# A change to a kernel

A Trainium2 kernel in raw Bass. Each change is traced through the code before it is run; then its result is given, and at the end why.

## The inputs

From the reference program:

~~~python
kernel_name = 'mk_seq_postln_d4_jaxref_r8_dfb3c9'
~~~

The reference program's inputs, by name, type and shape:

~~~text
L0_attn_x: float32 [8, 256, 128]
L0_attn_ln1_g: float32 [128]
L0_attn_ln1_b: float32 [128]
L0_attn_in_proj_w: float32 [256, 128]
L0_attn_conv_x_w: float32 [128, 1, 4]
L0_attn_conv_x_b: float32 [128]
L0_attn_conv_z_w: float32 [128, 1, 4]
L0_attn_conv_z_b: float32 [128]
L0_attn_x_proj_w: float32 [40, 128]
L0_attn_dt_proj_w: float32 [128, 8]
L0_attn_dt_proj_b: float32 [128]
L0_attn_A_log: float32 [128, 16]
L0_attn_Dp: float32 [128]
L0_attn_out_proj_w: float32 [128, 256]
L0_attn_ln2_g: float32 [128]
L0_attn_ln2_b: float32 [128]
L0_attn_mlp_w1: float32 [512, 128]
L0_attn_mlp_b1: float32 [512]
L0_attn_mlp_w2: float32 [128, 512]
L0_attn_mlp_b2: float32 [128]
L0_ffn_w_ln1: float32 [128]
L0_ffn_w_ln2: float32 [128]
L0_ffn_W_kvd: float32 [128, 32]
L0_ffn_W_qd: float32 [128, 32]
L0_ffn_W_ku: float32 [32, 64]
L0_ffn_W_qu: float32 [32, 64]
L0_ffn_W_vu: float32 [32, 128]
L0_ffn_W_ropeq: float32 [32, 64]
L0_ffn_W_ropek: float32 [128, 64]
L0_ffn_W_o: float32 [128, 128]
L0_ffn_Wg_s: float32 [128, 128]
L0_ffn_Wu_s: float32 [128, 128]
L0_ffn_Wd_s: float32 [128, 128]
L0_ffn_Wg_r: float32 [7, 128, 128]
L0_ffn_Wu_r: float32 [7, 128, 128]
L0_ffn_Wd_r: float32 [7, 128, 128]
L0_ffn_W_router: float32 [128, 7]
L0_ffn_routing_bias: float32 [7]
L1_attn_Wq: float32 [256, 128]
L1_attn_Wk: float32 [256, 128]
L1_attn_Wv: float32 [256, 128]
L1_attn_Wo: float32 [128, 256]
L1_ffn_w1: float32 [512, 128]
L1_ffn_b1: float32 [512]
L1_ffn_w2: float32 [128, 512]
L1_ffn_b2: float32 [128]
L2_attn_Wkqv: float32 [16, 128, 264]
L2_attn_bkqv: float32 [16, 264]
L2_attn_Wp: float32 [128, 128]
L2_attn_bp: float32 [128]
L2_ffn_router_w: float32 [8, 128]
L2_ffn_w1: float32 [8, 256, 128]
L2_ffn_b1: float32 [8, 256]
L2_ffn_w2: float32 [8, 128, 256]
L2_ffn_b2: float32 [8, 128]
L3_attn_W_attn: float32 [3072, 128]
L3_attn_b_attn: float32 [3072]
L3_attn_W_proj: float32 [128, 1024]
L3_attn_b_proj: float32 [128]
L3_ffn_gate_w: float32 [8, 128]
L3_ffn_wg: float32 [8, 128, 176]
L3_ffn_wu: float32 [8, 128, 176]
L3_ffn_wd: float32 [8, 176, 128]
L3_ffn_swg: float32 [128, 352]
L3_ffn_swu: float32 [128, 352]
L3_ffn_swd: float32 [352, 128]
~~~

## The kernel

This version passes the check below. Parts that the changes do not touch are left out, as marked.

~~~python
from contextlib import ExitStack
import numpy as np
import concourse.bass as bass
from concourse import mybir
F32 = mybir.dt.float32
BF16 = mybir.dt.bfloat16
ALU = mybir.AluOpType
ACT = mybir.ActivationFunctionType
AX = mybir.AxisListType
NB, T, D = 8, 256, 128
NC, NT = 4, 16
CH = 512
# ... lines 13 to 18 stand in the diff
    [("lng", 1), ("lnb", 1), ("cxb", 1), ("czb", 1), ("dtb", 1), ("dp", 1), ("ln2g", 1), ("ln2b", 1),
# ... lines 20 to 26 stand in the diff
    [("rt", 8), ("w1", 2048), ("b1", 16), ("w2", 2048), ("b2", 128)],
    [("wq", 1024), ("wk", 1024), ("wv", 1024), ("bq", 8), ("bk", 8), ("bv", 8), ("wp", 1024), ("bp", 128)],
    [("rt", 8), ("wg", 1792), ("wu", 1792), ("wd", 1792)],
]
WMAX = max(sum(n for _, n in w) for w in WEIGHTS) + 32
# ... lines 32 to 38 stand in the diff
LANES = 3
ROUTED = (1, 5, 7)
LANE = {0: 0, 1: 1, 2: 2, 3: 2}
PREP = -1
def places(entries):
    at, out = 0, {}
    for name, n in entries:
        out[name] = (at, n)
# ... lines 47 to 76 stand in the diff
    "0.y": {"b": (1, 2, 1)}, "0.m": {"T": (3, 4, 1)}, "0.h": {"b": (0, 1, 1)},
    "0.o": {"b": (0, 1, 1)},
    "1.n": {"T": (0, 1, 1)}, "1.kq": {"b": (0, 1, 1), "c": (0, 1, 1)}, "1.v": {"b": (0, 1, 1)},
# ... lines 80 to 113 left out
EMITS = {
    "0.n": {"ve": (0, 1), "rstd": (1, 1), "z0": (2, 1)}, "0.m": {"ve": (0, 1), "rstd": (1, 1), "z": (2, 1)},
    "0.e": {"ve": (0, 1), "rstd": (1, 1), "inv": (2, 1), "z": (3, 1)}, "1.r": {"x1": (0, 1)},
    "1.m": {"ve": (0, 1), "rstd": (1, 1), "inv": (2, 1), "z": (3, 1)},
    "f": {"ve": (0, 1), "rstd": (1, 1), "z": (2, 1)}, "g": {"ve": (0, 1), "rstd": (1, 1), "zg": (2, 1)},
# ... lines 119 to 125 stand in the diff
    "4.x": {"x4": (0, 1)}, "6.x": {"x6": (0, 1)}, "6.a": {"bq8": (0, 1)},
    "5.r": {"rt_v": (1, 1), "rt_a": (2, 1), "rt_w": (3, 1)}, "7.r": {"rt_v": (1, 1), "rt_a": (2, 1), "rt_w": (3, 1)}, "1.gw": {"gw": (0, 1)}, "5.gw": {"gw": (0, 1)},
    "7.gw": {"gw": (0, 1)}, "6.b": {"bias": (0, 1)},
}
KINDS = sorted({k for e in EMITS.values() for k in e} | {"km_a", "km_v", "dA"})
def emits(name, n):
# ... lines 132 to 135 left out
    return EMITS.get(name, {})
def parts_of(name, n):
    t = PARTS[name]
# ... lines 139 to 144 stand in the diff
    out = []
    def add(name, n=0, *needs):
        out.append((name, n, needs))
# ... lines 148 to 293 left out
AHEAD = {
# ... lines 295 to 299 left out
URGENT = {
# ... lines 301 to 309 left out
    ("6.v", 0): 32.00, ("6.v", 1): -67.00, ("7.dn", 1): 180.00, ("7.up", 0): 13.00, ("7.up", 1): -26.00, ("7.wt", 3):
    45.00}
HASTE = {
# ... lines 313 to 318 stand in the diff
    def __init__(self, i, free, full, done):
        self.i, self.free, self.full, self.done = i, free, full, done
# ... lines 321 to 323 left out
        self.parts, self.at = parts_of(name, n), 0
        self.open, self.tail, self.since, self.behind = 0, 0.0, LANDS.get((name, c), 0.0), []
def order_of_steps():
    steps, all_steps = {}, []
    for tasks in TASKS:
        before = None
        for s, c in tasks:
            mine = []
# ... lines 332 to 355 left out
    def tail(x):
# ... lines 357 to 366 left out
    for x in all_steps:
        if x not in done_tails:
            tail(x)
    order = {g: [] for g in "PAVGD"}
    free = dict.fromkeys("PAVGD", 0.0)
# ... lines 372 to 378 stand in the diff
    for x in all_steps:
# ... lines 380 to 385 left out
    while left:
        best = None
        for g in "PAVGD":
            for r, x in ready[g]:
                t = max(r, free[g])
                k = len(opened(x))
                if k > len(banks):
# ... lines 393 to 401 stand in the diff
        for h in x.parts[x.at][0]:
            ready[h].remove((r, x))
        x.parts[x.at] = g, x.parts[x.at][1 if g == x.parts[x.at][0][0] else 2]
# ... lines 405 to 410 stand in the diff
            full[i] += fulls
            uses[role, x.name, x.c, x.n if x.name != "f" else x.s] = Use(i, done[i], full[i], done[i] + gives)
            done[i] += gives
# ... lines 414 to 420 stand in the diff
        x.at += 1
        if x.at < len(x.parts):
            offer(end + HOP[g], x)
# ... lines 424 to 431 left out
def count_results(order):
    counts, total = {}, dict.fromkeys(KINDS, 0)
    for g in "PAVG":
        for name, s, c, n, p in order[g]:
            mine = [k for k, part in enumerate(parts_of(name, n)) if g in part[0]]
# ... lines 437 to 441 left out
def unit_of(s, u):
    return (u % 2, u // 2) if s == 4 else (u // 4, u % 4)
# ... lines 444 to 447 left out
    def wait_ge(self, sem, n):
        if n > self.seen.get(id(sem), 0):
            self.seen[id(sem)] = n
            self.e.wait_ge(sem, n)
# ... lines 452 to 457 left out
    def last(self):
        return self.sem, self.n
ROOM = 10912
def network(nc, x, ws, cf, cb, rep, rws, out):
    with ExitStack() as ctx:
# ... lines 463 to 468 left out
        bank = [ctx.enter_context(nc.psum_tensor(f"bank{i}", [128, 512], F32)) for i in range(8)]
        full = [sem(f"full{i}") for i in range(8)]
        done = [sem(f"done{i}") for i in range(8)]
        has = {k: sem("has_" + k) for k in KINDS}
# ... lines 473 to 476 left out
        d_ew, d_er = [sem(f"d_ew{c}") for c in range(NC)], [sem(f"d_er{c}") for c in range(NC)]
# ... lines 478 to 495 left out
        def cst(name, rows=128):
            a, n = cmap[name]
            return CF[0:rows, a:a + n]
# ... lines 499 to 501 left out
        def wt(s, name, lo=0, hi=128):
            a, n = wmaps[s][name]
            a += W_AT.get(s, 0)
            return W[W_IN[s]][lo:hi, a:a + n]
# ... lines 506 to 533 left out
        def s1(c, k):
            return ar(c, k * 512, 512)
# ... lines 536 to 544 left out
        def tiles_of(s, c, g):
            px, k = pexp(s, c, g // 3), g % 3
            at = [j * 384 + 256 for j in range(4)] if k == 2 else [(2 * k + j) * 384 + i * 128 for j in range(2) for i in range(2)]
# ... lines 548 to 552 left out
        def small(s, c, u):
            return ar(c, M_AT[s] + (u % 2) * 32, 32)
        def vz(s, c):
            return ar(c, 4608 if s == 1 else 0, 2080)
        def yt(s, c):
            return s1(c, 8) if s == 1 else ar(c, 2080, 512)
        def hidden(s, c, n):
            k = n % HIDDEN[s]
# ... lines 561 to 570 stand in the diff
        def spread(s, c):
# ... lines 572 to 580 left out
        def s3(c, k):
            return ar(c, k * 512, 512)
        def q4(c, i):
            return ar(c, 2720 + (i % 5) * 512, 512)
        def row4(c):
            return ar(c, 2656, 64)
# ... lines 587 to 605 left out
        def u(role, name, c, n=0):
            return uses[role, name, c, n]
        def filled(x):
            return full[x.i], x.full
        def free(x):
            return done[x.i], x.free
        def emptied(x):
            return done[x.i], x.done
        def after(kind, name, c, n=0, less=0):
# ... lines 615 to 653 left out
        def _(e):
# ... lines 655 to 658 left out
            def load_w(s):
                n, at = ws[s].shape[1], W_AT.get(s, 0)
# ... lines 661 to 676 left out
            for name, s, c, n, _ in order["D"]:
                if name == "0.wr":
                    on.wait_ge(*after("du", "0.du", c))
                    e.dma_start(rep[c], step0(c, 1)).then_inc(d_wr[c], 16)
                elif name == "0.rp":
                    g = group0(n)
                    on.wait_ge(d_wr[c], 16)
                    if n >= STATES:
                        y = uses["Y", "0.ac", c, 0]
                        on.wait_ge(full[y.i], y.full - 3 + (n - STATES) // 4)
# ... lines 687 to 695 stand in the diff
                    on.wait_ge(d_ew[c], 16 * (ROUTED.index(s) + 1))
                    if s == 1:
                        on.wait_ge(*filled(u("b", "1.rt", c)))
                    e.dma_start(to[:, 0:E * 512], w[0:E, :].rearrange("e t -> (e t)").unsqueeze(0).to_broadcast([128, E * 512])
                                ).then_inc(d_er[c], 16)
                    if s == 7:
                        w2 = w.rearrange("(m i) t -> i m t", i=2)
                        for i in range(2):
                            e.dma_start(to[48 * i:48 * i + 48, 4096:6144].rearrange("p (m t) -> p m t", m=4),
                                        w2[i].unsqueeze(0).to_broadcast([48, 4, 512])).then_inc(d_er[c], 16)
                        ones = cf[0, cmap["one"][0]:cmap["one"][0] + 128]
                        e.dma_start(to[96:128, 4096:6144].rearrange("p (m t) -> p m t", m=16),
                                    ones.unsqueeze(0).unsqueeze(0).to_broadcast([32, 16, 128])).then_inc(d_er[c], 16)
# ... lines 709 to 718 left out
        def _(e):
            on = Waits(e)
            def mm(o, lhsT, rhs, start=True, stop=True):
                return e.matmul(o, lhsT, rhs, start=start, stop=stop, skip_group_check=True)
# ... lines 723 to 734 left out
            def zeros(k):
                for _ in range(k):
                    mm(bank[7][:, 0:256], bias[:, 0:128], bias[:, 0:256])
# ... lines 738 to 741 left out
            for name, s, c, n, p in order["P"]:
# ... lines 743 to 900 left out
                elif name in ("1.pv", "4.pv"):
                    bb, m = unit_of(s, n)
# ... lines 903 to 912 left out
                elif name == "6.pv":
# ... lines 914 to 916 left out
                    for k in range(3):
                        on.wait_ge(*emptied(u("T", "6.tr", c, n * 3 + k)))
# ... lines 919 to 924 left out
                elif name == "1.wo":
                    b, ps = first(name, c)
                    on.wait_ge(*emptied(uses["Y", "1.pv", c, 0]))
                    for j in range(4):
                        js = slice(j * 128, (j + 1) * 128)
                        ins = mm(ps[:, js], yt(1, c)[:, js], wt(1, "wo"))
# ... lines 931 to 949 stand in the diff
                    for (b, ps), w in ((first(name, c, n), "wg"), (second(name, c, n), "wu")):
                        mm(ps[:, :], wt(s, w)[:, n * 128:(n + 1) * 128], xt).then_inc(full[b.i], 1)
                elif name in ("1.dn", "5.dn", "7.dn"):
                    o, h = uses["out", name, c, 0], hidden(s, c, n)
                    on.wait_ge(*free(o))
                    if n < SHARED[s]:
                        on.wait_ge(*emptied(u("c", f"{s}.up", c, n)))
                    else:
                        on.wait_ge(*after("gw", f"{s}.gw", c, n))
# ... lines 959 to 964 left out
                elif name == "5.bb":
                    o = uses["out", "5.dn", c, 0]
# ... lines 967 to 973 stand in the diff
                    b, ps = first(name, c, n)
                    mm(ps[:, :], lhs, wt(2, "wqkv")[:, 0:512]).then_inc(full[b.i], 1)
                    b2, ps2 = second(name, c, n)
                    mm(ps2[:, 0:256], lhs, wt(2, "wqkv")[:, 512:768]).then_inc(full[b2.i], 1)
                elif name == "2.u":
                    b = u("T", name, c, n)
                    on.wait_ge(*free(b))
                    on.wait_ge(*after("pn2", "2.t", c, n))
                    transposes(b, four(wk2(c, n)[:, 512:1024]))
                elif name == "2.h":
                    bb, h = n // 4, n % 4
                    b = u("S", name, c, n)
                    ps = bank[b.i]
                    on.wait_ge(*free(b))
# ... lines 988 to 993 left out
                elif name == "2.o":
                    bb, h = n // 4, n % 4
# ... lines 996 to 1132 left out
        def _(e):
# ... lines 1134 to 1143 left out
            def evict(b, o, a):
                on.wait_ge(*filled(b))
                act(o, a, ACT.Copy).then_inc(done[b.i], 1)
# ... lines 1147 to 1156 left out
            for name, s, c, n, p in order["A"]:
# ... lines 1158 to 1258 left out
                elif name in ("1.ex", "4.ex", "6.ex"):
                    unit, h = n // 2, n % 2
                    nm, px = small(s, c, unit), pexp(s, c, unit)
                    if s == 4:
                        on.wait_ge(*after("nm", name, c, n))
                    for j in (2 * h, 2 * h + 1):
                        on.wait_ge(*emptied(u(f"S{j}", "1.sc", c, unit) if s == 1 else u(f"S{j % 2}", name, c, n)))
                        if unit >= 2:
                            on.wait_ge(*after("rec", f"{s}.nm", c, n - 4))
# ... lines 1268 to 1271 left out
                    ins.then_inc(has["ex"], 1)
# ... lines 1273 to 1277 left out
                elif name in ("1.tr", "4.tr", "6.tr"):
                    b = u("T", name, c, n)
                    if n >= THIRDS[s]:
                        on.wait_ge(*summed(s, c, (n - THIRDS[s]) // 3))
# ... lines 1282 to 1292 stand in the diff
                        on.wait_ge(*shared_out(s, c, n - HIDDEN[s]))
                    on.wait_ge(*filled(b))
                    act(hidden(s, c, n), bank[b.i][:, :], ACT.Silu).then_inc(done[b.i], 1)
                elif name == "2.t":
                    b, b2 = u("b", name, c, n), u("c", name, c, n)
# ... lines 1298 to 1313 left out
                elif name == "3.h":
                    b = u("b", name, c, n)
                    on.wait_ge(*filled(b))
                    act(s3(c, n), bank[b.i][:, :], ACT.Gelu, bias=wt(3, "b1")[:, n:n + 1]).then_inc(done[b.i], 1)
# ... lines 1318 to 1320 left out
                elif name == "4.qk":
                    b, h = u("b", name, c, n), n % 4 * 4 + n // 4
                    if n >= 5:
                        on.wait_ge(*filled(u("S1", "4.ex", c, last_reader(n - 5))))
                    on.wait_ge(*emptied(u("b", "4.a", PREP)))
                    on.wait_ge(*filled(b))
# ... lines 1327 to 1333 stand in the diff
                        b = u("bc"[f], name, c, n)
                        if n >= HIDDEN[5]:
# ... lines 1336 to 1343 left out
                elif name == "6.qk":
                    b, m = u("c", name, c, n), unit_of(6, n)[1]
                    if n >= 2:
                        on.wait_ge(*filled(u("S1", "6.ex", c, 2 * n - 3)))
# ... lines 1348 to 1359 left out
        def _(e):
            on, own = Waits(e), Own(v_own)
            def tt(o, a, b, op):
                return e.tensor_tensor(o, a, b, op)
            def ts(o, a, s1_, s2_, op0, op1=None):
                return e.tensor_scalar(o, a, s1_, s2_, op0, op1) if op1 is not None else e.tensor_scalar(o, a, s1_, None, op0)
            def stt(o, a, s, b, op0, op1):
                return e.scalar_tensor_tensor(out=o, in0=a, scalar=s, in1=b, op0=op0, op1=op1)
            def reduce(o, a, op, negate=False):
                return e.tensor_reduce(o, a, AX.X, op, negate=negate)
# ... lines 1370 to 1386 left out
            def rms_norm(c, src):
# ... lines 1388 to 1393 left out
                tt(st(c, 32, 4).rearrange("p (j t) -> p j t", t=1), q3, mv[:, :, 1:2], ALU.add).then_inc(has["ve"], 1)
            def rms_inverse(name, c):
# ... lines 1396 to 1398 left out
                e.reciprocal(st(c, 52, 4), st(c, 48, 4)).then_inc(has["inv"], 1)
            def layer_apply(name, c, s, src, o):
                on.wait_ge(*after("rstd", name, c, s))
                for j in range(4):
                    js = slice(j * 128, (j + 1) * 128)
                    ins = ts(o[:, js], src[:, js], st(c, 24 + 2 * j, 1), st(c, 40 + j, 1), ALU.subtract, ALU.mult)
# ... lines 1405 to 1435 stand in the diff
                if name != "0.n":
# ... lines 1437 to 1547 left out
                elif name == "1.kq":
                    b, b2 = u("b", name, c, n), u("c", name, c, n)
# ... lines 1550 to 1561 left out
                elif name in ("1.ex", "4.ex", "6.ex"):
                    unit, h = n // 2, n % 2
                    bb, m = unit_of(s, unit)
                    nm, px, bias = small(s, c, unit), pexp(s, c, unit), sc6(c, bb, 0) if s == 6 else cstb("mask")
                    if unit >= 2:
                        on.wait_ge(*filled(u("T", f"{s}.tr", c, unit * 3 - 6 + h)))
                        on.wait_ge(*filled(u("T", f"{s}.tr", c, unit * 3 - 4)))
                        on.wait_ge(*after("pn", f"{s}.nm", c, n - 4))
                    if s == 6:
                        on.wait_ge(*after("bias", "6.b", c, bb))
                    else:
                        on.wait_ge(d_cb, 16)
                    for j in (2 * h, 2 * h + 1):
                        b = u(f"S{j}", "1.sc", c, unit) if s == 1 else u(f"S{j % 2}", name, c, n)
                        on.wait_ge(*filled(b))
                        e.tensor_tensor_reduce(px[:, j * 384:j * 384 + 128], bank[b.i][:, 0:128], bias[:, 0:128], -1.0,
# ... lines 1578 to 1592 stand in the diff
                    on.wait_ge(*after("ex", f"{s}.ex", c, n))
                    e.reciprocal(nm[:, 24 + 4 * h:28 + 4 * h], nm[:, 16 + 4 * h:20 + 4 * h]).then_inc(has["rec"], 1)
                elif name in ("1.tr", "4.tr", "6.tr"):
# ... lines 1596 to 1617 left out
                elif name == "1.wo":
# ... lines 1619 to 1621 left out
                    tt(s1(c, 3), bank[b.i][:, :], rows(1, c), ALU.add).then_inc(done[b.i], 1)
                elif name == "1.m" and p == 0:
                    on.wait_ge(*emptied(u("b", "1.wo", c)))
                    rms_norm(c, s1(c, 3))
                elif name == "1.m":
                    b = u("T", name, c)
                    on.wait_ge(*filled(b))
# ... lines 1629 to 1649 stand in the diff
                    on.wait_ge(*emptied(b))
                    on.wait_ge(*filled(b2))
                    tt(h, bank[b2.i][:, :], h, ALU.mult).then_inc(done[b2.i], 1)
# ... lines 1653 to 1658 left out
                elif name == "2.t" and p == 0:
                    b, wk = u("b", name, c, n), wk2(c, n)
                    ex, px = wk[:, 0:512], wk[:, 512:1024]
# ... lines 1662 to 1665 left out
                elif name == "2.t" and p == 1:
                    sq, sm = wk2(c, n)[:, 1024:1536], wk2(c, n)[:, 1536:1568]
                    on.wait_ge(*after("sq", name, c, n))
                    reduce(sm[:, 0:8], sq.rearrange("p (h d) -> p h d", d=64), ALU.add).then_inc(has["ss"], 1)
                elif name == "2.t":
                    px, sm = wk2(c, n)[:, 512:1024], wk2(c, n)[:, 1536:1568]
# ... lines 1672 to 1743 left out
                elif name == "4.qk":
                    b, h = u("b", name, c, n), n % 4 * 4 + n // 4
                    if n >= 5:
                        on.wait_ge(*filled(u("S1", "4.ex", c, last_reader(n - 5))))
                    on.wait_ge(*emptied(u("b", "4.a", PREP)))
                    on.wait_ge(*filled(b))
                    ts(q4(c, n), bank[b.i][:, :], SCALE4, pre[:, 32 + h:33 + h], ALU.mult, ALU.add).then_inc(done[b.i], 1)
# ... lines 1751 to 1756 left out
                elif name == "5.r" and p == 0:
                    b, sm = u("b", name, c), s3(c, 0)
                    lg, wt_ = sm[:, 0:32], sm[:, 32:64]
                    on.wait_ge(*filled(b))
# ... lines 1761 to 1777 stand in the diff
                    on.wait_ge(*filled(b))
                    e.tensor_copy(lg, bank[b.i][:, 0:32]).then_inc(done[b.i], 1)
                    on.wait_ge(*emptied(b))
                    on.wait_ge(*own.last())
                    own(reduce(sm[:, 128:132], v3(lg), ALU.max))
                    on.wait_ge(*own.last())
# ... lines 1784 to 1803 stand in the diff
                    ts(head0(c, 0), bank[b.i][:, :], wt(6, "bq")[:, 0:1], 0.125, ALU.add, ALU.mult).then_inc(done[b.i], 1)
                elif name == "6.s" and p == 0:
                    b = u("S", name, c, n)
                    on.wait_ge(*filled(b))
                    stt(sc6(c, n, 0), bank[b.i][:, 0:384], 0.0, cst("relum"), ALU.max, ALU.mult).then_inc(done[b.i], 1)
                elif name == "6.s":
                    b2 = u("C", name, c, n)
                    on.wait_ge(*filled(b2))
                    stt(sc6(c, n, 1), bank[b2.i][:, 0:384], -1.0, cst("outm"), ALU.mult, ALU.add).then_inc(done[b2.i], 1)
                elif name == "6.m":
                    r, bb = n // 2, n % 2
                    R, N, m8 = sc6(c, bb, 0), sc6(c, bb, 1), sc6(c, bb, 2, 16)
# ... lines 1816 to 1818 left out
                    parts = ((slice(0, 128), m8[:, 0:8]), (slice(128, 384), m8[:, 8:16]))
# ... lines 1820 to 1829 left out
                elif name == "6.b":
                    R, N = sc6(c, n, 0), sc6(c, n, 1)
# ... lines 1832 to 1853 left out
        def _(e):
# ... lines 1855 to 1858 left out
            for name, s, c, n, p in order["G"]:
# ... lines 1860 to 1889 left out
                    e.tensor_tensor(h, h, w, ALU.mult).then_inc(has["gw"], 1)
# ... lines 1891 to 1907 left out
                    e.tensor_tensor(d, d, s1(c, 5 + n), ALU.add).then_inc(has["kq"], 1)
# ... lines 1909 to 1920 left out
                elif name == "2.t":
                    wk = wk2(c, n)
                    on.wait_ge(*after("ss", name, c, n))
                    e.tensor_tensor(wk[:, 1544:1552], wk[:, 1536:1544], cst("mhalf")[:, 8:16], ALU.pow).then_inc(has["nr"], 1)
                elif name in ("1.vz", "4.vz"):
# ... lines 1926 to 1931 stand in the diff
                    rec = small(s, c, unit)[:, 24 + 4 * h:28 + 4 * h].rearrange("p (j t) -> p j t", t=2)
                    on.wait_ge(*after("rec", name, c, n))
                    e.tensor_tensor(px[:, :, 0:128], px[:, :, 0:128], rec[:, :, 0:1].to_broadcast([128, 2, 128]), ALU.mult)
# ... lines 1935 to 1946 left out
def lay_out(i):
    g = lambda p: (lambda n: np.asarray(i[p + n]))
    out = []
    L = g("L0_attn_")
# ... lines 1951 to 1958 left out
    L = g("L0_ffn_")
    def heads(a, at, rot=False):
# ... lines 1961 to 1966 left out
    kq = np.zeros((128, 128), np.float32)
# ... lines 1968 to 1975 left out
    qrr[32:64] = heads(L("W_ropeq"), 4, True)
    cat = lambda a, b: np.concatenate([b, a.transpose(1, 0, 2).reshape(128, -1)], 1)
# ... lines 1978 to 1984 stand in the diff
    L = g("L1_ffn_")
    out.append({"w1": fold(L("w1"), 4), "w2": L("w2"), "b1": cols(L("b1")), "b2": row(L("b2"))})
    L = g("L2_attn_")
    W, B = L("Wkqv"), L("bkqv")
    flat_ = lambda a: a.transpose(1, 0, 2).reshape(128, -1)
    turn = lambda a: a.transpose(2, 0, 1).reshape(128, -1)
# ... lines 1991 to 1993 left out
    L = g("L2_ffn_")
    out.append({"rt": L("router_w").T, "w1": L("w1").transpose(2, 0, 1).reshape(128, -1), "b1": cols(L("b1")),
                "w2": L("w2").reshape(8, 128, 2, 128).transpose(3, 0, 2, 1).reshape(128, -1), "b2": wide(L("b2"))})
    L = g("L3_attn_")
# ... lines 1998 to 2001 left out
    L = g("L3_ffn_")
    def up(a, sh):
        first = np.zeros((128, 256), np.float32)
        first[:, 0:224] = sh[:, 128:352]
        tail = np.zeros((128, 4, 128), np.float32)
# ... lines 2007 to 2015 left out
        packed.append(np.ascontiguousarray(np.concatenate([d[n] for n, _ in entries], 1)))
    return packed
def constants():
# ... lines 2019 to 2028 left out
    sc = np.float32(1.0 / np.sqrt(np.float32(8.0)))
    low = (p < q).astype(np.float32)
    tri = (p <= q).astype(np.float32)
    relum = np.concatenate([(q < p) & (q != 0), (q != 0) & (p >= 0), q < p], 1).astype(np.float32)
# ... lines 2033 to 2042 stand in the diff
    cf = np.concatenate([d[n] for n, _ in CONSTS], 1).astype(np.float32)
    m = np.where(q > p, NEG, 0.0)
# ... lines 2045 to 2048 left out
def kernel(**inputs):
# ... lines 2050 to 2062 left out
    rws = nc.dram_tensor("rws", (len(ROUTED) * NC, 8, CH), F32).ap()
# ... lines 2064 to 2066 left out
~~~

## The check

Each version is built for the chip and then run in the instruction-level simulator with its race detector on. The run must end, and the outputs must be finite and agree with the reference within bounds. A version can fail by a data race, a semaphore race, a deadlock, NaN or inf, wrong values, a read of memory that it has not written, or a refusal by the build. The simulator fills memory that was never written with NaN and refuses most reads of bytes that still belong to an earlier tile. The race detector takes semaphore waits and drains, with what follows from them, as order. Queue order serves between TensorE's matmuls and transposes, except in the row-tile case below; on another engine it does not order a compute instruction's write after an earlier compute instruction's read, whatever the distance. It also counts as data races, when nothing orders them, two engines on one PSUM bank and 32-partition quadrant, reads included; two matmuls from different row tiles of one tiling mode into one bank and quadrant; and two Pool instructions in which different Q7 cores both read or both write the same 16 partitions, the cores being counted from each operand's start partition. A wait on an engine's compute instruction covers its earlier compute instructions. Most reads of SBUF or PSUM bytes last written under another tensor's name are refused, padding included.

## Change 1, to the kernel above

~~~diff
--- before.py
+++ after.py
@@ -13,6 +13,7 @@
 NEG = -1.0e30
 OUTSIDE = -3.0e38
 TAKEN = -3.3e38
+ABSENT = -1.0e30
 BUDGET = 51 - 1
 ROUNDS = (BUDGET + 7) // 8
 WEIGHTS = [
@@ -20,7 +21,7 @@
      ("alog", 16), ("win", 256), ("xbc", 256), ("xdt", 128), ("dtw", 128),
      ("tap", 1024), ("sel", 512), ("wout", 256), ("w1", 512), ("b1", 4), ("w2", 512), ("b2", 128)],
     [("ln1", 1), ("ln2", 1), ("lat", 128), ("kq", 128), ("kr", 128), ("krr", 128), ("qr", 128), ("wv", 128),
-     ("wo", 128), ("rt", 7), ("rb", 28), ("wg", 1024), ("wu", 1024), ("wd", 1024)],
+     ("wo", 128), ("rt", 8), ("rb", 32), ("wg", 1024), ("wu", 1024), ("wd", 1024)],
     [("wqkv", 768), ("wo", 256)],
     [("w1", 512), ("w2", 512), ("b1", 4), ("b2", 128)],
     [("wk", 2048), ("wq", 2048), ("wv", 128), ("bk", 16), ("bq", 16), ("bv", 1), ("wp", 128), ("bp", 128)],
@@ -32,7 +33,7 @@
 W_AT = {3: WMAX - 1160, 2: WMAX}
 W_IN = {0: 0, 4: 0, 6: 0, 1: 1, 2: 1, 3: 1, 5: 1, 7: 1}
 CONSTS = [("ident", 128), ("mhalf", 20), ("one", 128), ("rows8", 128), ("cosk", 256), ("sink", 256), ("cosq", 256), ("sinq", 256), ("low", 128),
-          ("stm", 384), ("relum", 384), ("outm", 384), ("offd", 384), ("early", 64), ("hm", 4)]
+          ("stm", 384), ("relum", 384), ("outm", 384), ("offd", 384), ("hm", 4)]
 FIRST = 148
 FIRST0 = 1816
 CONSTB = [("mask", 384)]
@@ -47,30 +48,32 @@
         at += n
     return out, at
 PARTS = {
-    "0.a": "V.16 A.10 V.08", "0.n": "V1.43 G1.02 V1.50 P.95 A.70", "0.rb": "P.86", "0.in": "P3.54 A.67", "0.w": "V1.16",
-    "0.bc": "P1.77 A.51", "0.wr": "D1.3", "0.rp": "D1.5", "0.da": ("P1.48 A.74", "A.67"),
-    "0.dt": "P1.05 A2.35 V.43", "0.ln": "A.63", "0.dr": "V2.10", "0.du": "V1.40", "0.f": "P.48 A.28", "0.st": "V1.90", "0.db": "G1.27", "0.ac": "P1.50",
-    "0.y": "V.66 P2.35 V.60", "0.m": "V1.65 G1.21 A1.62 P.59 A.72", "0.h": "P1.04 A.62", "0.o": "P3.72 V.72",
-    "0.e": "V1.72 G1.65 V.85 A1.61", "1.r": "A1.61", "1.n": "P.51 A.61", "1.vz": "G1.83", "1.kq": "P1.78 V1.31 G1.15", "1.v": "P.90 A.69",
-    "1.km": ("A1.28", "V.96"), "1.sc": "P.95", "1.ex": "V1.13 A1.77", "1.nm": "V.10 G1.62", "1.tr": "P.55 A.54|V.64",
-    "1.pv": "P.82", "1.y": "A.57|V.66", "1.wo": "P1.02 V.65", "1.m": "V1.55 G1.11 V.31 A1.22 P.55 V1.28",
-    "1.rt": "P.85 V.14 A.17 V3.57", "1.up": "P1.75 A.56 V.63", "1.wt": "P.52 A.56", "1.gw": "G1.35", "1.e": "V.64",
-    "1.dn": "P1.00", "2.on": "G.10", "2.t": "P1.38 A.79 V1.25 G1.10 V.63 G1.62 V1.19", "2.u": "P.53 A.54",
-    "2.h": "P.61 V.48", "2.o": "P.72", "2.y": "V1.36", "2.z": "P.93 A.97 P1.88 V.67", "3.p": "V2.90 G2.30 P.62 A.48",
-    "3.h": "P.90 A.61", "3.o": "P3.57 V.69", "4.vz": "G1.77", "4.a": "V.09 P12.35 V.21", "0.b": "P.41 A.28",
-    "3.b": "P.41 A.28", "4.b": "P.73 A.16", "6.b2": "P2.20 A.16", "1.a": "P1.23 V.20 A.62", "0.x": "G2.45", "3.x": "G1.36",
-    "4.x": "G2.58", "6.x": "G1.27", "4.g": "P.89 A.48", "4.r": "P.80 V.20", "load": "D14.0", "4.v": "P.89 V.81",
-    "4.qk": "P.88 A.64|V.68", "4.ex": "P1.32 V1.70 A1.81", "4.nm": "V.10 G1.60", "4.tr": "P.46 A.54|V.64", "4.pv": "P.78",
-    "4.y": "A.57|V.66", "4.w": "P.96 V.69", "5.r": "P.84 V.82 A.21 V4.40", "5.wt": "P.51 A.53", "5.bb": "P1.08",
-    "5.gw": "G2.41", "5.e": "V.67", "5.up": "P1.75 A1.29", "5.dn": "P1.85", "6.p": ("P.86 V.73", "P.86 A.63"),
-    "6.s": "P.80 V.56 P.95 V.51", "6.a": "V.07", "6.m": "V1.33", "6.b": "V1.49", "6.qk": "P1.77 V.63 A.77",
-    "6.v": "P.90 A.56|V.66", "6.ex": "P.78 V1.14 A1.78", "6.nm": "V.10 G1.63", "6.tr": "P.46 A.54|V.64",
-    "6.pv": "P1.43 A.56|V.66", "6.o": "P.98", "6.e": "V.69", "7.r": "P.79 V.81 A.20 V3.88", "7.up": "P1.73 A.59 V.66",
-    "7.wt": "P.44 A.59", "7.gw": "G1.33", "7.dn": "P.93", "7.e": "V.64", "ew": "D2.0", "er": "D9.0",
-    "f": "V1.72 G1.22 A1.61 P.54 A.57|V.66", "g": "V1.42 G1.02 V1.07",
+    "0.a": "V.16 A.10 V.08", "0.n": "V1.43 G1.02 V1.12 P.46 A.70", "0.rb": "P.87", "0.in": "P3.43 A.67", "0.w": "V1.16",
+    "0.bc": "P1.73 A.56", "0.wr": "D1.3", "0.rp": "D1.5", "0.da": ("P.87 A.74", "A.70"),
+    "0.dt": "P.87 A2.35 V.43", "0.ln": "A.63", "0.dr": "V2.25", "0.du": "V1.40", "0.f": "P.25 A.28", "0.st": "V1.97", "0.db": "G1.27", "0.ac": "P.88",
+    "0.y": "V.68 P1.80 V.62", "0.m": "V1.68 G1.25 A1.62 P.45 A.74", "0.h": "P.87 A.65", "0.o": "P3.59 V.70",
+    "0.e": "V1.72 G1.65 V.85 A1.61", "1.r": "A1.61", "1.n": "P.45 A.63", "1.vz": "G1.83", "1.kq": "P1.73 V1.31 G1.20", "1.v": "P.91 A.72",
+    "1.km": ("A1.28", "V.96"), "1.sc": "P.67", "1.ex": "V1.13 A1.77", "1.nm": "V.13 G1.61", "1.tr": "P.45 A.55|V.64",
+    "1.pv": "P.67", "1.y": "A.57|V.66", "1.wo": "P.91 V.66", "1.m": "V1.60 G1.05 V.35 A1.24 P.45 V1.32",
+    "1.rt": "P.82 V.17 A.20 V3.30", "1.up": "P1.73 A.56 V.64", "1.wt": "P.42 A.56", "1.gw": "G1.30", "1.e": "V.64",
+    "1.dn": "P.90", "2.on": "G.10", "2.t": "P1.31 A.82 V1.25 G1.06 V.64 G1.62 V1.16", "2.u": "P.45 A.55",
+    "2.h": "P.66 V.50", "2.o": "P.68", "2.y": "V1.50", "2.z": "P.88 A1.0 P1.80 V.67", "3.p": "V4.40 G2.60 P.46 A.55",
+    "3.h": "P.87 A.64", "3.o": "P3.58 V.69", "4.vz": "G1.77", "4.a": "V.09 P12.35 V.21", "0.b": "P.27 A.28",
+    "3.b": "P.27 A.28", "4.b": "P.5 A.25", "6.b2": "P2.05 A.26", "1.a": "P1.0 V.25 A.62", "0.x": "G2.60", "3.x": "G1.28",
+    "4.x": "G1.28", "6.x": "G1.27", "4.g": "P.90 A.55", "4.r": "P.81 V.20", "load": "D14.0", "4.v": "P.90 V.85",
+    "4.qk": "P.87 A.66|V.70", "4.ex": "P1.31 V1.14 G.45 A1.77", "4.nm": "V.13 G1.61", "4.tr": "P.45 A.55|V.64", "4.pv": "P.67",
+    "4.y": "A.57|V.66", "4.w": "P.91 V.69", "5.r": "P.82 V1.40 A.22 V2.45", "5.wt": "P.42 A.55", "5.bb": "P.9",
+    "5.gw": "G2.36", "5.e": "V.67", "5.up": "P1.73 A1.27", "5.dn": "P1.80", "6.p": ("P.87 V.74", "P.87 A.66"),
+    "6.s": "P.66 V.55 P.88 V.54", "6.a": "V.07", "6.m": "V1.33", "6.b": "V1.49", "6.qk": "P1.73 V.66 A.81",
+    "6.v": "P.87 A.57|V.66", "6.ex": "P.66 V1.16 A1.77", "6.nm": "V.13 G1.61", "6.tr": "P.45 A.55|V.64",
+    "6.pv": "P1.31 A.56|V.66", "6.o": "P.90", "6.e": "V.69", "7.r": "P.82 V.83 A.21 V4.00", "7.up": "P1.73 A.58 V.66",
+    "7.wt": "P.42 A.59", "7.gw": "G1.28", "7.dn": "P.90", "7.e": "V.64", "ew": "D2.0", "er": "D9.0",
+    "f": "V1.70 G1.29 A1.61 P.45 A.57|V.66", "g": "V1.42 G1.02 V1.07",
 }
 TABLE = {"0.a": "e", "0.in": "s", "0.dt": "e", "0.ln": "n", "0.da": "e", "0.h": "g", "1.ex": "e", "1.rt": "e", "1.up": "s", "2.t": "e", "3.h": "g",
          "4.ex": "e", "5.r": "e", "5.up": "g", "6.ex": "e", "7.r": "e", "7.up": "s"}
+TILED = {"0.da": "r", "0.rb": "r", "1.sc": "r", "5.bb": "r", "0.f": "r", "0.b": "r", "3.b": "r", "1.a": "r", "0.ac": "c", "1.pv": "c", "4.pv": "c",
+         "1.wt": "c", "5.wt": "c", "7.wt": "c", "2.h": "q", "6.ex": "q", ("6.s", 0): "q", "6.pv": "d"}
 HOP = {"P": 0.25, "A": 0.15, "V": 0.15, "G": 0.15, "D": 2.0}
 OPENS = {
     "0.n": {"T": (3, 4, 1)}, "0.in": {"b": (0, 1, 1)}, "0.bc": {"b": (0, 1, 1)}, "0.dt": {"b": (0, 1, 1)}, "0.f": {"b": (0, 1, 1)},
@@ -119,7 +122,7 @@
     "0.w": {"taps": (0, 1)}, "0.dt": {"sf_a": (1, 1), "sf_e": (1, 1), "sf_f": (2, 1), "sf_t": (1, 1)}, "0.ln": {"sf_n": (0, 1)}, "0.du": {"du": (0, 1)},
     "0.db": {"dB": (0, 1)}, "0.st": {"hc": (0, 1)},
     "1.vz": {"vz": (0, 1)}, "4.vz": {"vz": (0, 1)}, "1.kq": {"kq": (2, 1)}, "1.rt": {"rt_a": (2, 1), "rt_w": (3, 1)},
-    "1.ex": {"ex": (1, 1)}, "4.ex": {"nm": (1, 1), "ex": (2, 1)}, "6.ex": {"ex": (2, 1)},
+    "1.ex": {"ex": (1, 1)}, "4.ex": {"nm": (2, 1), "ex": (3, 1)}, "6.ex": {"ex": (2, 1)},
     "1.nm": {"rec": (0, 1), "pn": (1, 1)}, "4.nm": {"rec": (0, 1), "pn": (1, 1)}, "6.nm": {"rec": (0, 1), "pn": (1, 1)},
     "2.on": {"on": (0, 1)}, "2.t": {"e2": (1, 1), "sq": (3, 1), "ss": (4, 1), "nr": (5, 1), "pn2": (6, 1)},
     "3.p": {"sgn": (0, 1), "bin": (1, 1)}, "4.a": {"qb": (0, 1)}, "1.a": {"kfold": (1, 1)}, "0.x": {"x0": (0, 1)}, "3.x": {"x3": (0, 1)},
@@ -139,6 +142,8 @@
     t = t[n % 2] if isinstance(t, tuple) else t
     both = [x.split("|") for x in t.split()]
     return [("".join(y[0] for y in x), float(x[0][1:]), float(x[-1][1:])) for x in both]
+def tiled(x):
+    return TILED.get((x.name, x.at), TILED.get(x.name, "F"))
 def last_reader(i):
     return 4 * (i // 4) + 2 + i % 4 // 2
 def stage_steps(s, c):
@@ -313,6 +318,7 @@
     "0.db": 1.10, "0.h": 0.30, "0.ln": 15.30, "0.n": 0.10, "0.rp": 1.70, "0.wr": 4.00, "0.y": 0.42, "1.gw": 0.50,
     "1.v": 0.20, "1.wt": 0.20, "4.a": 0.40, "4.vz": 2.40, "4.y": 5.30, "5.bb": 0.10, "5.r": 0.54, "6.ex": 0.05,
     "6.nm": 0.24, "6.p": 1.30, "6.tr": 0.08, "6.x": 0.10, "7.r": 0.41}
+STAY = {"stay": 0.00, "act": 0.50}
 LANDS = {("0.n", 2): 3.9, ("0.n", 0): 8.9, ("0.n", 1): 10.2, ("0.w", PREP): 8.6, ("0.a", PREP): 8.6, ("0.f", PREP): 9.6, ("0.b", PREP): 25.0}
 OVER = {4: (0,), 5: (1,), 6: (4,), 7: (3, 5)}
 class Use:
@@ -372,7 +378,7 @@
     ready = {g: [] for g in "PAVGD"}
     banks = [(0.0, i) for i in range(8)]
     full, done, uses, close = [0] * 8, [0] * 8, {}, {}
-    table = "e"
+    table, tiles = "e", "F"
     def offer(since, x):
         for g in x.parts[x.at][0]:
             ready[g].append((since, x))
@@ -393,9 +399,10 @@
                     continue
                 if k:
                     t = max(t, sorted(banks)[k - 1][0])
-                other = 1 if g == "A" and TABLE.get(x.name, table) != table else 0
-                key = (t + other * 0.5 - HASTE.get(x.name, 0.0), -x.tail - AHEAD.get((x.s, x.c), 0.0)
-                       - URGENT.get(x.name, 0.0) - URGENT.get((x.name, x.c), 0.0))
+                other = STAY["act"] if g == "A" and TABLE.get(x.name, table) != table else 0.0
+                turn = STAY["stay"] if g == "P" and tiled(x) != tiles else 0.0
+                key = (t - HASTE.get(x.name, 0.0) + other, -x.tail - AHEAD.get((x.s, x.c), 0.0)
+                       - URGENT.get(x.name, 0.0) - URGENT.get((x.name, x.c), 0.0) + turn)
                 if best is None or key < best[0]:
                     best = key, g, t, r, x
         key, g, t, r, x = best
@@ -405,6 +412,13 @@
         if g == "A" and x.name in TABLE:
             t += 1.3 if TABLE[x.name] != table else 0.0
             table = TABLE[x.name]
+        more = 0.0
+        if g == "P":
+            if tiled(x) != tiles:
+                more = 0.16 if t < free[g] + 0.1 else 0.09
+            elif t > free[g] + 0.1:
+                more = 0.09
+            tiles = tiled(x)
         for role, last, fulls, gives in opened(x):
             banks.sort()
             i = banks.pop(0)[1]
@@ -414,7 +428,7 @@
             close.setdefault((last[0], x.s, x.c, last[1], last[2]), []).append(i)
         p = sum(1 for part in x.parts[:x.at] if part[0] == g)
         order[g].append((x.name, x.s, x.c, x.n, p))
-        end = t + x.parts[x.at][1]
+        end = t + x.parts[x.at][1] + more
         free[g] = end
         for i in close.pop((x.name, x.s, x.c, x.n, x.at), []):
             banks.append((end + HOP[g], i))
@@ -561,10 +575,10 @@
             return ar(c, 6144 + k * 1024, 1024) if s == 5 else ar(c, (8736 if s == 1 else 8192) + k * 512, 512)
         def shares_at(s, c):
             return ar(c, 4608 if s == 1 else 2048, (BLOCKS[s] - SHARED[s]) * 512)
-        def turned(s, c, E):
-            return (s1(c, 0) if s == 1 else s3(c, 2))[0:E, :]
+        def turned(s, c):
+            return (s1(c, 0) if s == 1 else s3(c, 2))[0:8, :]
         def router(s, c):
-            return s1(c, 7)[:, 128:156] if s == 1 else s3(c, 0)[:, 32:64]
+            return (s1(c, 7) if s == 1 else s3(c, 0))[:, 32:64]
         def shared_out(s, c, n):
             o = uses["out", f"{s}.dn", c, 0]
             return full[o.i], o.full - (BLOCKS[s] - 1 + (s == 5)) + n
@@ -687,9 +701,8 @@
                     e.dma_start(ring0(c, n), rep[c][8 * g:8 * g + 8, :].unsqueeze(0).to_broadcast([16, 8, 512])
                                 ).then_inc(repeated(c, n)[0], 16)
                 elif name == "ew":
-                    E = 7 if s == 1 else 8
                     on.wait_ge(*emptied(u("T", f"{s}.wt", c)))
-                    e.dma_start(rws[ROUTED.index(s) * NC + c][0:E, :], turned(s, c, E)).then_inc(d_ew[c], 16)
+                    e.dma_start(rws[ROUTED.index(s) * NC + c], turned(s, c)).then_inc(d_ew[c], 16)
                 elif name == "er":
                     E = 7 if s == 1 else 8
                     w, to = rws[ROUTED.index(s) * NC + c], shares_at(s, c)
@@ -931,19 +944,18 @@
                     ins.then_inc(full[b.i], 1)
                 elif name in ("1.rt", "5.r", "7.r"):
                     b, ps = first(name, c)
-                    k = 7 if s == 1 else 8
                     if s == 1:
                         on.wait_ge(*emptied(u("T", "1.m", c)))
                     xt = s1(c, 5) if s == 1 else cols_(s, c)
                     for j in range(4):
-                        ins = mm(ps[:, j * k:j * k + k], xt[:, j * 128:(j + 1) * 128], wt(s, "rt"))
+                        ins = mm(ps[:, j * 8:j * 8 + 8], xt[:, j * 128:(j + 1) * 128], wt(s, "rt"))
                     ins.then_inc(full[b.i], 1)
                 elif name in ("1.wt", "5.wt", "7.wt"):
-                    b, E = u("T", name, c), 7 if s == 1 else 8
+                    b = u("T", name, c)
                     on.wait_ge(*free(b))
                     on.wait_ge(*after("rt_w", "1.rt" if s == 1 else f"{s}.r", c))
                     for j in range(4):
-                        ins = e.transpose(bank[b.i][0:E, j * 128:(j + 1) * 128], router(s, c)[:, j * E:(j + 1) * E], cst("ident"))
+                        ins = e.transpose(bank[b.i][0:8, j * 128:(j + 1) * 128], router(s, c)[:, j * 8:(j + 1) * 8], cst("ident"))
                     ins.then_inc(full[b.i], 1)
                 elif name in ("1.up", "7.up"):
                     xt = s1(c, 5) if s == 1 else cols_(s, c)
@@ -967,7 +979,7 @@
                     on.wait_ge(*emptied(u("T", "5.wt", c)))
                     for j in range(4):
                         js = slice(j * 128, (j + 1) * 128)
-                        ins = mm(bank[o.i][:, js], turned(5, c, 8)[:, js], wt(5, "b2", 0, 8), False, True)
+                        ins = mm(bank[o.i][:, js], turned(5, c)[:, js], wt(5, "b2", 0, 8), False, True)
                     ins.then_inc(full[o.i], 1)
                 elif name == "2.t":
                     lhs = cols_(2, c)[:, n * 128:(n + 1) * 128]
@@ -1282,11 +1294,11 @@
                     evict(b, third(s, c, n), bank[b.i][:, :])
                 elif name == "1.rt":
                     on.wait_ge(*emptied(u("b", name, c)))
-                    lg = s1(c, 7)[:, 0:28]
+                    lg = s1(c, 7)[:, 0:32]
                     act(lg, lg, ACT.Exp, scale=-1.0).then_inc(has["rt_a"], 1)
                 elif name in ("1.wt", "5.wt", "7.wt"):
-                    b, E = u("T", name, c), 7 if s == 1 else 8
-                    evict(b, turned(s, c, E), bank[b.i][0:E, :])
+                    b = u("T", name, c)
+                    evict(b, turned(s, c), bank[b.i][0:8, :])
                 elif name in ("1.up", "7.up"):
                     b = u("b", name, c, n)
                     if n >= HIDDEN[s]:
@@ -1327,7 +1339,7 @@
                     act(q4(c, n), bank[b.i][:, :], ACT.Identity, bias=pre[:, 32 + h:33 + h], scale=SCALE4).then_inc(done[b.i], 1)
                 elif name in ("5.r", "7.r"):
                     on.wait_ge(*after("rt_v", name, c))
-                    at = s3(c, 0)[:, 32:64] if name == "5.r" else s3(c, 0)[:, 0:32]
+                    at = s3(c, 0)[:, 32:72] if name == "5.r" else s3(c, 0)[:, 0:32]
                     act(at, at, ACT.Exp).then_inc(has["rt_a"], 1)
                 elif name == "5.up":
                     for f in range(2):
@@ -1405,31 +1417,25 @@
                 return ins
             def v3(a):
                 return a.rearrange("p (j e) -> p j e", j=4)
-            def top_two(vals, E, s):
-                k = 4 * E * E
-                a = s[0][:, 0:k].rearrange("p (j e f) -> p j e f", j=4, e=E)
-                b = s[1][:, 0:k].rearrange("p (j e f) -> p j e f", j=4, e=E)
-                mine = vals.unsqueeze(3).to_broadcast([128, 4, E, E])
-                other = vals.unsqueeze(2).to_broadcast([128, 4, E, E])
-                tri = cst("early").rearrange("p (e f) -> p e f", e=8)[:, 0:E, 0:E].unsqueeze(1).to_broadcast([128, 4, E, E])
-                own(tt(a, other, mine, ALU.is_gt))
-                own(tt(b, other, mine, ALU.is_equal))
+            def largest(vals, m8):
+                for j in range(4):
+                    own(e.max(m8[:, j * 8:j * 8 + 8], vals[:, j * 8:j * 8 + 8]))
                 on.wait_ge(*own.last())
-                own(tt(b, b, tri, ALU.mult))
+            def take_two(o, vals, m8):
+                own(e.memset(v3(m8)[:, :, 2:8], TAKEN))
                 on.wait_ge(*own.last())
-                own(tt(a, a, b, ALU.add))
-                on.wait_ge(*own.last())
-                own(reduce(s[2][:, 0:4 * E], s[0][:, 0:k].rearrange("p (x f) -> p x f", f=E), ALU.add))
-                on.wait_ge(*own.last())
-                own(ts(s[3][:, 0:4 * E], s[2][:, 0:4 * E], 2.0, None, ALU.is_lt))
-                on.wait_ge(*own.last())
-                return s[3][:, 0:4 * E]
-            def shares(wt_, sums, E):
-                own(reduce(sums[:, 0:4], v3(wt_), ALU.add))
+                for j in range(4):
+                    js = slice(j * 8, j * 8 + 8)
+                    own(e.match_replace(o[:, js], m8[:, js], vals[:, js], TAKEN))
+            def scaled(vals, sums, parts):
+                own(reduce(sums[:, 0:4], parts, ALU.add))
                 on.wait_ge(*own.last())
                 own(e.reciprocal(sums[:, 4:8], sums[:, 0:4]))
                 on.wait_ge(*own.last())
-                return tt(v3(wt_), v3(wt_), sums[:, 4:8].unsqueeze(2).to_broadcast([128, 4, E]), ALU.mult)
+                own(tt(v3(vals), v3(vals), sums[:, 4:8].unsqueeze(2).to_broadcast([128, 4, 8]), ALU.mult))
+            def kept(o, marked, vals):
+                on.wait_ge(*own.last())
+                return stt(o, marked, TAKEN, vals, ALU.is_equal, ALU.mult)
             on.wait_ge(d_c, 16)
             begun = set()
             for name, s, c, n, p in order["V"]:
@@ -1578,15 +1584,6 @@
                                                3.4e38, ALU.add, ALU.min, nm[:, 2 * j:2 * j + 1])
                         e.tensor_tensor_reduce(px[:, j * 384 + 128:(j + 1) * 384], bank[b.i][:, 128:384], bias[:, 128:384], -1.0,
                                                3.4e38, ALU.add, ALU.min, nm[:, 2 * j + 1:2 * j + 2]).then_inc(done[b.i], 1)
-                    if s == 4:
-                        n2 = nm[:, 4 * h:4 * h + 4].rearrange("p (j i) -> p j i", i=2)
-                        r = row4(c)[:, bb * 32:bb * 32 + 32].rearrange("p (i j r) -> p j i r", i=2, j=4)[:, 2 * h:2 * h + 2, :, m]
-                        on.wait_ge(*emptied(u("b", "4.r", c)))
-                        for j in range(2):
-                            on.wait_ge(*emptied(u(f"S{j}", name, c, n)))
-                        own(tt(n2, n2, r, ALU.subtract))
-                        on.wait_ge(*own.last())
-                        tt(n2, n2, r, ALU.add).then_inc(has["nm"], 1)
                 elif name in ("1.nm", "4.nm", "6.nm"):
                     unit, h = n // 2, n % 2
                     nm = small(s, c, unit)
@@ -1629,21 +1626,21 @@
                     ts(s1(c, 5), bank[b.i][:, :], wt(1, "ln2"), None, ALU.mult).then_inc(done[b.i], 1)
                     own(tt(s1(c, 6), s1(c, 3), rows(1, c), ALU.add))
                 elif name == "1.rt" and p == 0:
-                    b, lg = u("b", name, c), s1(c, 7)[:, 0:28]
-                    on.wait_ge(*filled(b))
-                    tt(lg, bank[b.i][:, 0:28], wt(1, "rb"), ALU.add).then_inc(done[b.i], 1)
+                    b, lg = u("b", name, c), s1(c, 7)[:, 0:32]
+                    on.wait_ge(*filled(b))
+                    tt(lg, bank[b.i][:, 0:32], wt(1, "rb"), ALU.add).then_inc(done[b.i], 1)
                 elif name == "1.rt":
                     sm = s1(c, 7)
-                    lg, pr, wt_ = sm[:, 0:28], sm[:, 32:60], sm[:, 128:156]
+                    lg, wt_, pr, m8, mk = (sm[:, k:k + 32] for k in (0, 32, 64, 96, 128))
                     on.wait_ge(*after("rt_a", name, c))
                     own(ts(lg, lg, 1.0, None, ALU.add))
                     on.wait_ge(*own.last())
                     own(e.reciprocal(pr, lg))
                     on.wait_ge(*own.last())
-                    kp = top_two(v3(pr), 7, [s1(c, 8)[:, 0:256], s1(c, 8)[:, 256:512], sm[:, 64:96], sm[:, 96:128]])
-                    own(tt(wt_, pr, kp, ALU.mult))
-                    on.wait_ge(*own.last())
-                    shares(wt_, sm[:, 160:168], 7).then_inc(has["rt_w"], 1)
+                    largest(pr, m8)
+                    take_two(mk, pr, m8)
+                    scaled(pr, sm[:, 160:168], v3(m8)[:, :, 0:2])
+                    kept(wt_, mk, pr).then_inc(has["rt_w"], 1)
                 elif name in ("1.up", "7.up"):
                     b, b2 = u("b", name, c, n), u("c", name, c, n)
                     h = hidden(s, c, n)
@@ -1761,17 +1758,19 @@
                     e.tensor_copy(lg, bank[b.i][:, 0:32]).then_inc(done[b.i], 1)
                     on.wait_ge(*emptied(b))
                     on.wait_ge(*own.last())
-                    own(reduce(sm[:, 128:132], v3(lg), ALU.max))
-                    on.wait_ge(*own.last())
-                    tt(v3(wt_), v3(lg), sm[:, 128:132].unsqueeze(2).to_broadcast([128, 4, 8]), ALU.subtract).then_inc(has["rt_v"], 1)
+                    m8 = sm[:, 96:128]
+                    largest(lg, m8)
+                    top = v3(m8)[:, :, 0:1]
+                    own(tt(v3(wt_), v3(lg), top.to_broadcast([128, 4, 8]), ALU.subtract))
+                    tt(sm[:, 64:72].rearrange("p (j e) -> p j e", j=4), v3(m8)[:, :, 0:2], top.to_broadcast([128, 4, 2]), ALU.subtract
+                       ).then_inc(has["rt_v"], 1)
                 elif name == "5.r":
                     sm = s3(c, 0)
-                    lg, wt_ = sm[:, 0:32], sm[:, 32:64]
-                    kp = top_two(v3(lg), 8, [s3(c, 1)[:, 0:256], s3(c, 1)[:, 256:512], sm[:, 64:96], sm[:, 96:128]])
+                    lg, wt_, m8, mk = sm[:, 0:32], sm[:, 32:64], sm[:, 96:128], sm[:, 128:160]
+                    take_two(mk, lg, m8)
                     on.wait_ge(*after("rt_a", name, c))
-                    own(tt(wt_, wt_, kp, ALU.mult))
-                    on.wait_ge(*own.last())
-                    shares(wt_, sm[:, 132:140], 8).then_inc(has["rt_w"], 1)
+                    scaled(wt_, sm[:, 160:168], sm[:, 64:72].rearrange("p (j e) -> p j e", j=4))
+                    kept(wt_, mk, wt_).then_inc(has["rt_w"], 1)
                 elif name == "7.r" and p == 0:
                     b, sm = u("b", name, c), s3(c, 0)
                     lg, wt_ = sm[:, 0:32], sm[:, 32:64]
@@ -1784,20 +1783,19 @@
                     tt(v3(lg), v3(lg), sm[:, 128:132].unsqueeze(2).to_broadcast([128, 4, 8]), ALU.subtract).then_inc(has["rt_v"], 1)
                 elif name == "7.r":
                     sm = s3(c, 0)
-                    lg, wt_ = sm[:, 0:32], sm[:, 32:64]
+                    lg, wt_, m8, mk = sm[:, 0:32], sm[:, 32:64], sm[:, 96:128], sm[:, 128:160]
                     on.wait_ge(*after("rt_a", name, c))
-                    own(shares(lg, sm[:, 132:140], 8))
-                    on.wait_ge(*own.last())
-                    kp = top_two(v3(lg), 8, [s3(c, 1)[:, 0:256], s3(c, 1)[:, 256:512], sm[:, 64:96], sm[:, 96:128]])
-                    own(tt(wt_, lg, kp, ALU.mult))
-                    on.wait_ge(*own.last())
-                    own(reduce(sm[:, 140:144], v3(wt_), ALU.add))
-                    on.wait_ge(*own.last())
-                    own(ts(sm[:, 140:144], sm[:, 140:144], 1e-20, None, ALU.add))
-                    on.wait_ge(*own.last())
-                    own(e.reciprocal(sm[:, 144:148], sm[:, 140:144]))
-                    on.wait_ge(*own.last())
-                    tt(v3(wt_), v3(wt_), sm[:, 144:148].unsqueeze(2).to_broadcast([128, 4, 8]), ALU.mult).then_inc(has["rt_w"], 1)
+                    scaled(lg, sm[:, 160:168], v3(lg))
+                    on.wait_ge(*own.last())
+                    largest(lg, m8)
+                    own(reduce(sm[:, 168:172], v3(m8)[:, :, 0:2], ALU.add))
+                    take_two(mk, lg, m8)
+                    own(ts(sm[:, 168:172], sm[:, 168:172], 1e-20, None, ALU.add))
+                    on.wait_ge(*own.last())
+                    own(e.reciprocal(sm[:, 172:176], sm[:, 168:172]))
+                    on.wait_ge(*own.last())
+                    own(tt(v3(lg), v3(lg), sm[:, 172:176].unsqueeze(2).to_broadcast([128, 4, 8]), ALU.mult))
+                    kept(wt_, mk, lg).then_inc(has["rt_w"], 1)
                 elif name == "6.p" and n == 0:
                     b = u("b", name, c, n)
                     on.wait_ge(*filled(b))
@@ -1926,6 +1924,17 @@
                     if s == 1:
                         on.wait_ge(*after("x1", "1.r", c))
                     e.memset(vz(s, c), 0.0).then_inc(has["vz"], 1)
+                elif name == "4.ex":
+                    unit, h = n // 2, n % 2
+                    bb, m = unit_of(4, unit)
+                    n2 = small(4, c, unit)[:, 4 * h:4 * h + 4].rearrange("p (j i) -> p j i", i=2)
+                    r = row4(c)[:, bb * 32:bb * 32 + 32].rearrange("p (i j r) -> p j i r", i=2, j=4)[:, 2 * h:2 * h + 2, :, m]
+                    on.wait_ge(*emptied(u("b", "4.r", c)))
+                    for j in range(2):
+                        on.wait_ge(*emptied(u(f"S{j}", name, c, n)))
+                    own(e.tensor_tensor(n2, n2, r, ALU.subtract))
+                    on.wait_ge(*own.last())
+                    e.tensor_tensor(n2, n2, r, ALU.add).then_inc(has["nm"], 1)
                 elif name in ("1.nm", "4.nm", "6.nm"):
                     unit, h = n // 2, n % 2
                     px = pexp(s, c, unit)[:, h * 768:(h + 1) * 768].rearrange("p (j x) -> p j x", x=384)
@@ -1978,7 +1987,8 @@
     out.append({"ln1": cols(L("w_ln1")), "ln2": cols(L("w_ln2")),
                 "lat": wide(np.concatenate([L("W_kvd"), L("W_qd")], 1).T), "kq": kq, "kr": heads(L("W_ropek"), 4),
                 "krr": heads(L("W_ropek"), 4, True), "qr": qrr, "wv": wide(L("W_vu")), "wo": L("W_o"),
-                "rt": L("W_router"), "rb": np.tile(L("routing_bias").reshape(1, 7), (128, 4)),
+                "rt": np.concatenate([L("W_router"), np.zeros((128, 1), np.float32)], 1),
+                "rb": np.tile(np.append(L("routing_bias"), np.float32(ABSENT)).reshape(1, 8), (128, 4)),
                 "wg": cat(L("Wg_r"), L("Wg_s")), "wu": cat(L("Wu_r"), L("Wu_s")), "wd": cat(L("Wd_r"), L("Wd_s"))})
     L = g("L1_attn_")
     out.append({"wqkv": np.concatenate([L("Wq").T, L("Wk").T, L("Wv").T], 1), "wo": fold(L("Wo").T, 2)})
@@ -2033,10 +2043,9 @@
     outm = np.concatenate([(q > p), np.zeros((128, 128), bool), q > p], 1).astype(np.float32) * np.float32(OUTSIDE)
     outm[outm == 0] = 0.0
     offd = np.concatenate([(q != p), np.ones((128, 128), bool), q != p], 1).astype(np.float32) * np.float32(NEG)
-    e, g = np.arange(8)[:, None], np.arange(8)[None, :]
     d = {"ident": f(np.eye(128)), "cosk": cos, "sink": sin, "cosq": cos * sc, "sinq": sin * sc, "low": low,
          "stm": np.concatenate([tri, np.ones((128, 128), np.float32), tri], 1), "relum": relum,
-         "outm": outm, "offd": offd, "early": f((g < e).astype(np.float32).reshape(1, 64)),
+         "outm": outm, "offd": offd,
          "mhalf": f(np.array([[-0.5] * 8 + [0.5] * 8 + [-1.0] * 4])), "one": np.ones((128, 128), np.float32),
          "rows8": np.concatenate([(q[:, 0:32] == 8 * k + p % 8) for k in range(4)], 1).astype(np.float32),
          "hm": (p // 8 % 4 == np.arange(4)[None, :]).astype(np.float32)}
~~~

### Trace

1. Hunks in order.
 - `ABSENT = -1.0e30` is new. Step 1 weights `rt` go 7 to 8 and `rb` 28 to 32. `early` leaves CONSTS.
 - PARTS costs change, and `4.ex` becomes `P V G A`. `TILED`, `tiled`, `STAY` and `more` enter the scheduler. EMITS for `4.ex` moves `nm` to part 2 and `ex` to part 3.
 - `turned` and `router` become 8 wide, and `ew` stores 8 rows. `1.rt` and `*.wt` write 8 columns or rows per block.
 - ScalarE: `1.rt` Exp covers 32 columns, `5.r` Exp covers 32:72.
 - VectorE: `top_two` and `shares` give way to `largest`, `take_two`, `scaled`, `kept`. The `4.ex` row fix leaves VectorE and appears on Pool.
 - `lay_out` pads the router with a zero column and the bias with `ABSENT`.

2. Weight space. Step 1 holds 2 + 7*128 + 8 + 32 + 3*1024 = 4010 columns. The largest set, step 7, is 8 + 5376 = 5384, so WMAX is 5416. Step 3 shares W[1] from 5416 - 1160 = 4256, above 4010. No overlap arises.

3. Scheduler. Does the extra part break the bookkeeping? `x.parts` is built from PARTS, and parts 0 to 3 of `4.ex` are P, V, G, A. The S banks are released by VectorE's `.then_inc(done[b.i], 1)`, and the added G part reads no PSUM. `count_results` already walks "PAVG". The new EMITS indices, `nm` at 2 and `ex` at 3, match the G and A parts. `turn` only adds 0.00 to the key, and `more` only lengthens estimated time. Emission still advances one part after another, so no cycle is introduced by the printed lines. OPENS for `4.ex` is left out.

4. `4.ex` on Pool. Which order holds `n2`? VectorE writes it by two `tensor_tensor_reduce` per bank, and the second increments `done`. Pool waits `emptied(u(f"S{j}", name, c, n))` for j = 0 and 1, which covers the earlier reduce on VectorE too. It waits `emptied(u("b", "4.r", c))` for the row values. The subtract goes through `own`, is awaited by `on.wait_ge(*own.last())`, and the add increments `nm`. Operands are SBUF, `small` and `row4`, so the Trainium skill's PSUM page, which bars GpSimd from PSUM, is respected. All start at partition 0, so each core keeps its own partitions. Pool's `own` setup stands among left-out lines 1855 to 1858 and cannot be confirmed.

5. Reader and reuse of `n2`. ScalarE waits `after("nm", ...)` before Exp. VectorE rewrites the slot two units later after `after("pn", f"{s}.nm", c, n - 4)`. That `pn` comes from Pool's `4.nm` after `rec`, which follows `ex`, which follows `nm`. The WAR closes. VectorE loses the waits on 4.r, but it no longer touches `row4` there.

6. Router shapes. `1.rt` matmuls write `ps[:, j*8:j*8+8]`, columns 0:32 over j = 0..3, and VectorE reads 0:32. `wt` is sm[:, 32:64] for all three routed steps, and `router` reads 32:64. Transposes fill bank rows 0:8, ScalarE evicts 8 rows, and `ew` stores 8 rows by 512 into an `rws` entry of (8, 512). `er` still fetches E = 7 for step 1. Every row read is written.

7. `5.r`. Part 0: `largest` on j = 0..3 writes m8 at 96:128 and waits. `wt_` at 32:64 and 64:72 are written, and the second increments `rt_v`. A wait on it covers the earlier VectorE write. ScalarE exponentiates 32:72, 40 columns, all written. In part 1 `take_two` overwrites m8 entries 2:8 of each group of eight, while the earlier subtracts read only entries 0:2. `match_replace` writes 128:160. `scaled` uses 160:168, clear of both. `kept` waits on `own.last()`, then writes `wt_`. The top weights sum to exp(0) + exp(second - top), as the chosen pair should.

8. `7.r`. Part 0 still uses 128:132 for the maximum, read by the subtract that gives `rt_v`. Part 1 waits `rt_a`, which follows `rt_v`, before `mk` overwrites 128:160. The sum in 168:172 is awaited inside `take_two` before the 1e-20 add. The rescaling of `lg` waits for the reciprocal, which follows the `match_replace` reads. Ordered.

9. `1.rt` order. `pr` at 64:96, m8 at 96:128, mk at 128:160 and sums at 160:168 are disjoint. `largest` waits, `take_two` waits on its memset, and the waits in `scaled` cover the `match_replace` reads before `pr` is scaled. Each VectorE read after write has its semaphore, as the Trainium skill's VectorE page demands despite DRAIN.

10. `1.rt` values, for the padded column. Its router weights are zero, so its logit is 0, and `tt(lg, bank..., wt(1, "rb"), ALU.add)` gives -1.0e30. Is that harmless, as NEG is under an ordinary softmax? The next line is `act(lg, lg, ACT.Exp, scale=-1.0)`. By the Trainium skill's ScalarE page the affine comes before the function, so the argument is +1.0e30. fp32 exp overflows above about 88.7, so the result is +inf. This happens in columns 7, 15, 23 and 31 on all 128 partitions for each c.

11. Where the inf goes. `ts(lg, lg, 1.0, None, ALU.add)` leaves inf, and `e.reciprocal(pr, lg)` yields 0. The seven real sigmoids are positive, so the pad is not chosen and the final weights stay finite. The routing answer would therefore be right, but SBUF holds inf for two instructions. The old code took only seven finite columns and produced none. The other masks go the safe way: NEG is driven to exp of a large negative number, while this sign is reversed.

12. Weighing. Steps 2 to 9 show order and shapes that close. The remaining point is the inf of step 10, certain on every schedule and met in step 1. If non-finite intermediates are refused, the run stops there; if only outputs are tested, the reciprocal absorbs it. The forecast leans to inf on the way.

Verdict before the run: it produces NaN or inf (chance of passing: 40 in 100).

### Result

The version produced NaN or inf.

~~~text
NonfiniteError: dt.float32@arena_set+25408:[[32736, 128], [1, 32]]_acted has 512 nonfinite elements, 12.5%
~~~

## Trying a fix

Step 10 found this: the padded column reaches ScalarE's Exp with scale -1.0 as +1.0e30. Four such columns on 128 partitions make the message's 512 elements, 12.5% of the [1, 32] row over 128 partitions. ABSENT must sink the pad's sigmoid while keeping that Exp finite.

~~~diff
--- before.py
+++ after.py
@@ -14,5 +14,5 @@
 OUTSIDE = -3.0e38
 TAKEN = -3.3e38
-ABSENT = -1.0e30
+ABSENT = -60.0
 BUDGET = 51 - 1
 ROUNDS = (BUDGET + 7) // 8
~~~

The padded logit becomes -60, so Exp gives about 1.1e26 and the reciprocal about 8.8e-27, both finite normal fp32 values. The pad stays below every real sigmoid unless a real logit falls near -60, which is unlikely. No space or order changes. The remaining risk is a second fault after step 1's router, in the new selection code or in Pool's 4.ex, whose own setup is not printed. Chance of passing: 85 in 100.

The patched version passed the check.

The patched version passed, so the bias was the fault and nothing behind it fails in the simulator; it was not run on a chip. It cures the overflow and gives up no part of the change. The margin is narrower than a mask's: -60 keeps the pad unchosen only while at least two real logits stay above it in each group, which the drawn inputs satisfy and the code does not enforce.

## Why change 1 failed

The rule is the one that step 10 cites: the scale and bias are applied before the function, so `scale=-1.0` turns a large negative bias into a large positive argument. The check names NaN or inf as a failure but asks for finiteness only of the outputs; the message shows that a non-finite value on the way also fails. The kernel before the change had 28 real columns and no pad.

Harm on a chip is unclear: a reciprocal of inf giving 0 would leave the routing right, but that result is not established here.

The trace in hindsight. Step 10 decided the case.

Step 11 is false in "SBUF holds inf for two instructions". `e.reciprocal(pr, lg)` writes `pr`, so `lg` keeps the inf in sm[:, 0:32] until that strip is written again. Its "yields 0" for an infinite input is an assumption that no run tested.

Step 4 rests on left-out lines for Pool's `own`, and step 3 on the left-out OPENS entry for `4.ex`. The result settles step 12's doubt whether a non-finite intermediate is refused. The patched version passed with the Pool part of `4.ex` unchanged, so steps 4 and 5 hold in the simulator.

To carry over. When a column is padded so that it can never be chosen, carry its fill value through the scale and function that follow: a large negative bias is safe before exp(x) but overflows before exp(-x).
